# First layer's aggregation: granularity of the handshake between the TensorE sums and the VectorE accumulation

A Trainium2 kernel in raw Bass, reviewed for correctness before it was run.

## The reference

~~~python
import numpy as np
import jax
import jax.numpy as jnp
def _softmax(x, axis=-1):
    return jax.nn.softmax(x, axis=axis)
def _gelu(x):
    return jax.nn.gelu(x, approximate=True)
def _silu(x):
    return jax.nn.silu(x)
def _sigmoid(x):
    return jax.nn.sigmoid(x)
def _layernorm(x, axis=-1, eps=1e-05):
    m = jnp.mean(x, axis=axis, keepdims=True)
    v = jnp.var(x, axis=axis, keepdims=True)
    return (x - m) / jnp.sqrt(v + eps)
def _scatter_add(tgt, idx, src, axis=0):
    return tgt.at[idx].add(src)
def _segment_sum(src, seg, n):
    return jax.ops.segment_sum(src, seg, n)
kernel_name = 'mk_gnn_preln_d2_gnn_r8_42a9e3'
def setup_inputs(seed: int=0):
    np.random.seed(seed)
    _w = jnp.asarray
    def _rec_inputs():
        import jax
        import jax.numpy as jnp
        _gk = jax.random.key(seed)
        x = -0.000202 + 1 * jax.random.normal(jax.random.fold_in(_gk, 1), (6250, 128), jnp.float32)
        _s = jax.random.randint(jax.random.fold_in(_gk, 2), (50000,), 0, 6250, jnp.int32)
        _d = jax.random.randint(jax.random.fold_in(_gk, 3), (50000,), 0, 6250, jnp.int32)
        _loop = jnp.arange(6250, dtype=jnp.int32)
        src = jnp.concatenate([_s, _d, _loop])
        dst = jnp.concatenate([_d, _s, _loop])
        _o = jnp.argsort(dst, stable=True)
        src = src[_o]
        dst = dst[_o]
        edge_attr_64 = 0.000102155 + 1.00015 * jax.random.normal(jax.random.fold_in(_gk, 12), (106250, 64), jnp.float32)
        edge_weight = jax.random.uniform(jax.random.fold_in(_gk, 14), (106250,), jnp.float32, 0.0, 0.999999)
        return (x, src, dst, edge_attr_64, edge_weight)
    x, src, dst, edge_attr_64, edge_weight = _rec_inputs()
    def _L0_gnn_setup():
        import jax, jax.numpy as jnp
        import numpy as np
        N, E, F_IN, H, C = (6250, 100000, 128, 4, 32)
        NEG_SLOPE = 0.2
        key = jax.random.key(seed)
        k1, k2, k3, k4, k5, k6, k7 = jax.random.split(key, 7)
        nodes = jax.random.normal(k1, (N, F_IN), dtype=jnp.float32)
        senders = jax.random.randint(k2, (E,), 0, N, dtype=jnp.int32)
        receivers = jax.random.randint(k3, (E,), 0, N, dtype=jnp.int32)
        W = jax.random.normal(k4, (F_IN, H * C), dtype=jnp.float32) / np.sqrt(F_IN)
        b_lin = jnp.zeros((H * C,), dtype=jnp.float32)
        alpha = jax.random.normal(k5, (1, H, 2 * C), dtype=jnp.float32)
        bias = jnp.zeros((H * C,), dtype=jnp.float32)
        return {'nodes': nodes, 'senders': senders, 'receivers': receivers, 'W': W, 'b_lin': b_lin, 'alpha': alpha, 'bias': bias}
    _L0_gnn_all = _L0_gnn_setup()
    _L0_gnn_in = {k: v for k, v in _L0_gnn_all.items() if k in ('W', 'b_lin', 'alpha', 'bias')}
    del _L0_gnn_all
    def _L1_gnn_setup():
        import jax, jax.numpy as jnp
        import numpy as np
        N_NODES = 12500
        N_EDGES = 62500
        IN_CH = 128
        EDGE_CH = 64
        def _glorot(key, shape):
            fan_in, fan_out = (shape[0], shape[1])
            lim = (6.0 / (fan_in + fan_out)) ** 0.5
            return jax.random.uniform(key, shape, jnp.float32, -lim, lim)
        key = jax.random.key(seed)
        ks = jax.random.split(key, 14)
        x = jax.random.normal(ks[0], (N_NODES, IN_CH), jnp.float32)
        edge_index = jax.random.randint(ks[1], (2, N_EDGES), 0, N_NODES, jnp.int64)
        edge_attr = jax.random.normal(ks[2], (N_EDGES, EDGE_CH), jnp.float32)
        timestamps = jax.random.uniform(ks[3], (N_EDGES,), jnp.float32)
        We1 = _glorot(ks[4], (EDGE_CH, 2 * EDGE_CH))
        be1 = jnp.zeros((2 * EDGE_CH,), jnp.float32)
        We2 = _glorot(ks[5], (2 * EDGE_CH, IN_CH))
        be2 = jnp.zeros((IN_CH,), jnp.float32)
        Wt = _glorot(ks[6], (1, IN_CH))
        bt = jnp.zeros((IN_CH,), jnp.float32)
        Wn1 = _glorot(ks[7], (2 * IN_CH, IN_CH))
        bn1 = jnp.zeros((IN_CH,), jnp.float32)
        Wn2 = _glorot(ks[8], (IN_CH, IN_CH))
        bn2 = jnp.zeros((IN_CH,), jnp.float32)
        return {'x': x, 'edge_index': edge_index, 'edge_attr': edge_attr, 'timestamps': timestamps, 'We1': We1, 'be1': be1, 'We2': We2, 'be2': be2, 'Wt': Wt, 'bt': bt, 'Wn1': Wn1, 'bn1': bn1, 'Wn2': Wn2, 'bn2': bn2}
    _L1_gnn_all = _L1_gnn_setup()
    _L1_gnn_in = {k: v for k, v in _L1_gnn_all.items() if k in ('We1', 'be1', 'We2', 'be2', 'Wt', 'bt', 'Wn1', 'bn1', 'Wn2', 'bn2')}
    del _L1_gnn_all
    return {'x': x, 'src': src, 'dst': dst, 'edge_attr_64': edge_attr_64, 'edge_weight': edge_weight, 'L0_gnn_W': _L0_gnn_in['W'], 'L0_gnn_b_lin': _L0_gnn_in['b_lin'], 'L0_gnn_alpha': _L0_gnn_in['alpha'], 'L0_gnn_bias': _L0_gnn_in['bias'], 'L1_gnn_We1': _L1_gnn_in['We1'], 'L1_gnn_be1': _L1_gnn_in['be1'], 'L1_gnn_We2': _L1_gnn_in['We2'], 'L1_gnn_be2': _L1_gnn_in['be2'], 'L1_gnn_Wt': _L1_gnn_in['Wt'], 'L1_gnn_bt': _L1_gnn_in['bt'], 'L1_gnn_Wn1': _L1_gnn_in['Wn1'], 'L1_gnn_bn1': _L1_gnn_in['bn1'], 'L1_gnn_Wn2': _L1_gnn_in['Wn2'], 'L1_gnn_bn2': _L1_gnn_in['bn2']}
def reference(x, src, dst, edge_attr_64, edge_weight, L0_gnn_W, L0_gnn_b_lin, L0_gnn_alpha, L0_gnn_bias, L1_gnn_We1, L1_gnn_be1, L1_gnn_We2, L1_gnn_be2, L1_gnn_Wt, L1_gnn_bt, L1_gnn_Wn1, L1_gnn_bn1, L1_gnn_Wn2, L1_gnn_bn2):
    import jax
    import jax.numpy as jnp
    def _L0_gnn_ref(nodes, senders, receivers, W, b_lin, alpha, bias):
        import jax, jax.numpy as jnp
        import numpy as np
        N, E, F_IN, H, C = (6250, 100000, 128, 4, 32)
        NEG_SLOPE = 0.2
        n = nodes.shape[0]
        x = nodes @ W + b_lin
        loop = jnp.arange(n, dtype=senders.dtype)
        snd = jnp.concatenate([senders, loop])
        rcv = jnp.concatenate([receivers, loop])
        sent = x[snd]
        recvd = x[rcv]
        feat = jnp.concatenate([sent, recvd], axis=1).reshape(-1, H, 2 * C)
        logits = jnp.sum(feat * alpha, axis=-1)
        logits = jax.nn.leaky_relu(logits, negative_slope=NEG_SLOPE)
        seg_max = jax.ops.segment_max(logits, rcv, num_segments=n)
        e = jnp.exp(logits - seg_max[rcv])
        denom = jax.ops.segment_sum(e, rcv, num_segments=n)
        att = e / denom[rcv]
        msgs = att[:, :, None] * sent.reshape(-1, H, C)
        out = jax.ops.segment_sum(msgs, rcv, num_segments=n)
        out = out.reshape(-1, H * C)
        out = out + bias
        return out
    def _L1_gnn_ref(x, edge_index, edge_attr, timestamps, We1, be1, We2, be2, Wt, bt, Wn1, bn1, Wn2, bn2):
        import jax, jax.numpy as jnp
        import numpy as np
        N_NODES = 12500
        N_EDGES = 62500
        IN_CH = 128
        EDGE_CH = 64
        def _glorot(key, shape):
            fan_in, fan_out = (shape[0], shape[1])
            lim = (6.0 / (fan_in + fan_out)) ** 0.5
            return jax.random.uniform(key, shape, jnp.float32, -lim, lim)
        ts = timestamps[:, None]
        ef = jax.nn.relu(edge_attr @ We1 + be1) @ We2 + be2
        tw = jax.nn.sigmoid(ts @ Wt + bt)
        ef = ef * tw
        row, col = (edge_index[0], edge_index[1])
        combined = jnp.concatenate([x[row], ef], axis=1)
        msg = jax.nn.relu(combined @ Wn1 + bn1) @ Wn2 + bn2
        out = jax.ops.segment_sum(msg, col, num_segments=x.shape[0])
        return out + x
    edge_index = jnp.stack([src, dst])
    h = jnp.maximum(_layernorm(x, axis=-1), 0.0)
    x = x + _L0_gnn_ref(h, src, dst, L0_gnn_W, L0_gnn_b_lin, L0_gnn_alpha, L0_gnn_bias)
    h = jnp.maximum(_layernorm(x, axis=-1), 0.0)
    x = x + _L1_gnn_ref(h, edge_index, edge_attr_64, edge_weight, L1_gnn_We1, L1_gnn_be1, L1_gnn_We2, L1_gnn_be2, L1_gnn_Wt, L1_gnn_bt, L1_gnn_Wn1, L1_gnn_bn1, L1_gnn_Wn2, L1_gnn_bn2)
    return x
_drawn_inputs = setup_inputs
def setup_inputs(seed=0):
    import zlib
    import numpy as np
    out = dict(_drawn_inputs(seed))
    spreads = {'L0_gnn_b_lin': (0.0, 0.1),
     'L0_gnn_bias': (0.0, 0.1),
     'L1_gnn_be1': (0.0, 0.32),
     'L1_gnn_be2': (0.0, 0.1),
     'L1_gnn_bt': (0.0, 0.64),
     'L1_gnn_bn1': (0.0, 0.1),
     'L1_gnn_bn2': (0.0, 0.1)}
    factors = {'edge_weight': 8.0, 'L1_gnn_Wt': 6.954}
    for name, (base, spread) in spreads.items():
        noise = np.random.default_rng([zlib.crc32(name.encode()), seed]).standard_normal(out[name].shape)
        drawn = base * np.exp(spread * noise) if base else spread * noise
        out[name] = jnp.asarray(drawn.astype(out[name].dtype))
    for name, factor in factors.items():
        out[name] = (out[name] * factor).astype(out[name].dtype)
    return out
~~~

## The kernel before

This version passed the check below.

Parts that the change does not touch are left out, as marked.

~~~python
from contextlib import ExitStack
import concourse.bass as bass
from concourse import mybir
from concourse.alu_op_type import AluOpType as ALU
P = 128
N = 6250
E = 106250
CH = 128
EC = 64
HEADS = 4
HC = CH // HEADS
SH = 2
NB = (N + P - 1) // P
NPAD = NB * P
UA = 3
UNITS_A = -(-NB // UA)
X_PARTS = [(0, 1), (1, 2), (2, 4), (4, 6), (6, 8), (8, 11), (11, 14), (14, UNITS_A)]
UB = 4
UNITS = -(-NB // UB)
EARLY = 3
TG = 4
GE = TG * P
RG = 8
HALF = RG // 2
GROUPS = -(-E // (GE * RG)) * RG
TILES = GROUPS * TG
ROUNDS = GROUPS // RG
EPAD = TILES * P
RT = RG * TG
ACCW = (N + P + P - 1) // P * P
BIG = 1.0e38
EPS = 1e-5
LCOL = 5
RW = CH + SH
FW = CH + HEADS
Q4 = P // TG
RING = 3 * RG
SPAN_SIZES = [HALF] + [RG] * (ROUNDS - 1) + [HALF]
SPANS = [(sum(SPAN_SIZES[:r]), z) for r, z in enumerate(SPAN_SIZES)]
TURNS = len(SPANS)
RAW_TURNS = 2
RAW = sum(SPAN_SIZES[:RAW_TURNS]) * TG
WORK = UNITS_A + RAW // UA
ZERO_PARTS = 5
LINE_TILES = [g * TG for g in range(28, GROUPS, 14)]
LINE_STEP = 15
# ... lines 47 to 50 left out
PROJ_SLOTS = 3
LINE_SLOTS = 3
ACT_BATCH = 16
ACT_TURNS = 4
ACT_ROUND = P // ACT_TURNS
ACT_TILES0 = [SPANS[r][0] * TG + 1 for r in range(ACT_TURNS + 2, TURNS, ACT_TURNS)]
EMPTY = range(-(-E // P), TILES)
BATCH = 16
ENDS = [max(0, N - max(0, E - (g + 1) * GE)) // P if g < GROUPS - 1 else NB for g in range(GROUPS)]
FIRST_END = next(g for g in range(GROUPS) if ENDS[g] > 0)
PARTS = GROUPS - FIRST_END
CUTS = [0] + ENDS[FIRST_END:]
assert all(0 < y - x <= TG for x, y in zip(CUTS, CUTS[1:]))
ACT_ROWS = 4
ACT_STEP = P // ACT_ROWS
ACT_TILES = [g * TG for g in range(ACT_STEP + 2, GROUPS, ACT_STEP)]
assert sum(SPAN_SIZES) == GROUPS and all(z % HALF == 0 for z in SPAN_SIZES)
def gnn_layers(nc, a, out, table1, table2, table3):
    fp32, bf16, i32 = mybir.dt.float32, mybir.dt.bfloat16, mybir.dt.int32
    ACT = mybir.ActivationFunctionType
    AX = mybir.AxisListType
    ds = bass.ds
    ctx = ExitStack()
    with ctx:
        ctx.enter_context(nc.allow_non_contiguous_dma(reason="columns of 128 numbers"))
        def sb(name, shape, dt=fp32, st=ctx):
            return st.enter_context(nc.sbuf_tensor(name, shape, dt))
        def sem(name):
            return ctx.enter_context(nc.semaphore(name))
        pair = [ctx.enter_context(nc.psum_tensor(f"pair{n}", [P, 2, 512], fp32)) for n in range(2)]
        upper = [ctx.enter_context(nc.psum_tensor(f"bank{n}", [P, 512], fp32)) for n in range(4, 8)]
        bank = [pair[n // 2][:, n % 2, :] for n in range(4)] + [b[:, :] for b in upper]
        both_sums = [pair[n][:, :, :] for n in range(2)]
        row_sums = [bank[0], bank[2]]
        stat_sums = [bank[1], bank[3]]
        x_rows = sb("x_rows", [P, NB, CH])
# ... lines 87 to 99 left out
        index = sb("index", [P, TILES], i32)
        onehot = sb("onehot", [P, 2, TG, P])
        count = sb("count", [P, NB])
        bn2_all = sb("bn2_all", [P, CH])
        wn2 = sb("wn2", [P, CH])
        first_in, idx_in, dst_in, rel_done = (sem(n) for n in ("first_in", "idx_in", "dst_in", "rel_done"))
        with ExitStack() as st:
            rows0 = sb("rows0", [P, RING * TG, RW], st=st)
            rows_x = sb("rows_x", [P, LINE_SLOTS, RW], st=st)
            line_index = sb("line_index", [1, len(LINE_TILES) * P], i32, st)
            bias_all = sb("bias_all", [P, CH], st=st)
            dst_int = sb("dst_int", [P, TILES], i32, st)
            act_index0 = dst_int[0:1, 0:len(ACT_TILES0) * P]
            first_all = sb("first_all", [P, TILES], i32, st)
            dn = sb("dn", [SH * (RT + 2) - 2, 2, P + 2], i32, st)
# ... lines 115 to 187 left out
            (pen_ready, pen_turned, lg_kept, lg_turned, seg_ready, ends_turned, rows_ready, carry_turned, delta_ready, spread, shift_ready,
             top_ready, w_ready, w_turned, ew_ready, factor_done) = (
                sem(n) for n in ("pen_ready", "pen_turned", "lg_kept", "lg_turned", "seg_ready", "ends_turned", "rows_ready", "carry_turned",
                                 "delta_ready", "spread", "shift_ready", "top_ready", "w_ready", "w_turned", "ew_ready", "factor_done"))
            oh0, scaled0, agg0, acc0 = (sem(n) for n in ("oh0", "scaled0", "agg0", "acc0"))
            half_in = [sem(f"half_in{s}") for s in range(RING // HALF)]
            line_in = [sem(f"line_in{s}") for s in range(LINE_SLOTS)]
            line_index_in = sem("line_index_in")
            act_row_in = [sem(f"act_row_in{s}") for s in range(2)]
# ... lines 197 to 205 left out
            def gathered_until(g):
                own = [n for n in range((g // HALF + 1) * HALF * TG) if n // TG % RING // HALF == g % RING // HALF and n not in LINE_TILES and n not in ACT_TILES0 and n not in EMPTY]
                return 16 * len(own)
            def line_total(j):
                return 16 * P * (j // LINE_SLOTS + 1)
            def row_of(n):
                if n in LINE_TILES:
                    return rows_x[:, LINE_TILES.index(n) % LINE_SLOTS, :]
                if n in ACT_TILES0:
                    return rows_w[:, ACT_TILES0.index(n) % 2, :]
                return rows0[:, n % (RING * TG), :]
            def ring_parts(r):
                n, end = SPANS[r][0] * TG, (SPANS[r][0] + SPANS[r][1]) * TG
                cuts = sorted({n, end, *(x for x in range(n, end) if x % (RING * TG) == 0), *(x + d for x in LINE_TILES + ACT_TILES0 for d in (0, 1) if n <= x + d < end)})
                return list(zip(cuts, cuts[1:]))
            def parts_after(r):
                return (4, 5, 6, 7) if r == TURNS - 1 else ()
            def data_cols(v, r):
                return v.rearrange("o w (h n) -> o w h n", h=SH)[:, :, :, 1:tiles(r) + 1]
            def turned_cols(base, r):
                return bank[6][0:1, base:base + 2 * SH * pitch(r)].rearrange("o (w h n) -> o w h n", w=2, h=SH)[:, :, :, 0:tiles(r)]
            with nc.Block() as block:
                @block.sync
                def _(sp):
                    def load_x(c):
                        u0, u1 = X_PARTS[c]
                        b0, b1 = u0 * UA, min(u1 * UA, NB)
                        sp.dma_start(x_rows[:, b0:b1, :], a["x"][b0 * P:b1 * P, :].rearrange("(b p) c -> p b c", p=P)).then_inc(x_in[c], 16)
                    def halo(r):
                        at = sum(SH * pitch(q) for q in range(r))
                        sp.dma_start(dn[0:lines(r), r % 2, :], a["dst_halo"][at:at + lines(r), :]).then_inc(dn_in[r % 2], 16)
                    regs = [sp.alloc_register(f"line{q}") for q in range(BATCH)]
                    def line(j):
                        if j >= LINE_SLOTS:
                            sp.wait_ge(agg0, LINE_TILES[j - LINE_SLOTS] // TG + 1)
                        for o in range(0, P, BATCH):
                            sp.load(regs, line_index[0:1, j * P + o:j * P + o + BATCH])
                            for q, v in enumerate(regs):
                                row = sp.snap(v, min_val=0, max_val=N - 1)
                                sp.dma_start(rows_x[o + q:o + q + 1, j % LINE_SLOTS, :], table1[ds(row, 1), :]).then_inc(line_in[j % LINE_SLOTS], 16)
                    sp.dma_start(index[:, 0:RAW], a["src_tile"][:, 0:RAW]).then_inc(raw_idx_in, 16)
                    for c in range(len(X_PARTS)):
                        load_x(c)
                    sp.dma_start(index[:, RAW:], a["src_tile"][:, RAW:]).then_inc(idx_in, 16)
                    sp.dma_start(dst_first[:, :], a["dst_first"]).then_inc(first_in, 16)
                    sp.dma_start(dst_int[:, :], a["dst_tile"]).then_inc(dst_in, 16)
                    sp.dma_start(first_all[:, :], a["dst_first"].rearrange("o t -> (o t)").partition_broadcast(P)).then_inc(dst_in, 16)
                    sp.dma_start(bias_all[:, :], a["bias"].partition_broadcast(P)).then_inc(bias_in, 16)
                    sp.dma_start(wn2[:, :], a["Wn2"]).then_inc(w2_in, 16)
                    sp.dma_start(bn2_all[:, :], a["bn2"].partition_broadcast(P)).then_inc(w2_in, 16)
                    sp.dma_start(line_index[:, :], a["src_lines"]).then_inc(line_index_in, 16)
                    halo(0)
                    halo(1)
                    for w in range(UNITS_A):
                        b0, b1 = starts(w), starts(w) + size(w)
                        sp.wait_ge(logits_in, w + 1)
# ... lines 262 to 265 left out
                    sp.dma_start(act_index0, a["src_act0"]).then_inc(act_index0_in, 16)
                    for j in range(len(LINE_TILES)):
                        line(j)
                    sp.wait_ge(w2_in, 32)
                @block.gpsimd
                def _(gp):
                    gp.memset(alpha_bd[:, :], 0.0).then_inc(const_set, 1)
                    gp.iota(iota_int[:, :], pattern=[[1, P]], base=0, channel_multiplier=0).then_inc(iota_done, 1)
                    gp.iota(iota_cint[:, :], pattern=[[1, 1]], base=0, channel_multiplier=1).then_inc(iota_done, 1)
                    gp.memset(ident[:, :], 0.0).then_inc(sel_done, 1)
                    gp.wait_ge(sel_done, 1)
                    gp.affine_select(out=ident[:, :], in_=ident[:, :], compare_op=ALU.not_equal, fill=1.0, base=0,
                                     pattern=[[-1, P]], channel_multiplier=1).then_inc(sel_done, 1)
                    gp.memset(eps_col[:, :], EPS).then_inc(sel_done, 1)
                    gp.wait_ge(raw_idx_in, 16)
                    for n in range(RAW):
                        gp.indirect_dma_start(rows0[:, n, 0:CH], None, a["x"],
                                              bass.IndirectOffsetOnAxis(index[:, n:n + 1], 0)).then_inc(half_in[n // (TG * HALF)], 16)
                    gp.wait_ge(idx_in, 16)
                    gp.wait_ge(table_out, 16 * UNITS_A)
                    for g in range(RAW // TG, GROUPS):
                        if g >= RING:
                            gp.wait_ge(agg0, g - RING + 1)
                        for n in range(g * TG, (g + 1) * TG):
                            if n not in LINE_TILES and n not in ACT_TILES0 and n not in EMPTY:
                                gp.indirect_dma_start(rows0[:, n % (RING * TG), :], None, table1,
                                                      bass.IndirectOffsetOnAxis(index[:, n:n + 1], 0)).then_inc(half_in[g % RING // HALF], 16)
                @block.vector
                def _(dve):
                    regs = [dve.alloc_register(f"first0_{q}") for q in range(HALF * TG)]
                    dve.memset(stat_sums[0][:, :], 0.0).then_inc(set_done, 1)
                    dve.memset(stat_sums[1][:, :], 0.0).then_inc(set_done, 1)
                    dve.memset(select[:, :, :], 0.0).then_inc(set_done, 1)
                    dve.memset(select_w[:, :, :], 0.0).then_inc(set_done, 1)
                    dve.memset(edge_w[:, :, :, SH:SH + 1], 1.0).then_inc(set_done, 1)
                    for z in sizes:
                        dve.memset(pens[z][:, :, :], -BIG).then_inc(set_done, 1)
                        dve.memset(edge_of[z][:, :, :], -BIG).then_inc(set_done, 1)
                        dve.memset(lg_cols[z][:, :], 0.0).then_inc(set_done, 1)
                    dve.wait_ge(set_done, 5 + 3 * len(sizes))
                    for h in range(SH):
                        dve.memset(select[:, h, h * HC:(h + 1) * HC], 1.0).then_inc(set_done, 1)
                        dve.memset(select_w[:, h, h::Q4], 1.0).then_inc(set_done, 1)
                    dve.wait_ge(iota_done, 2)
# ... lines 310 to 401 left out
                        settle()
                        note(dve.scalar_tensor_tensor(top0[0:n, :], tail_pen[0:n, :], bank[7][0:n, 1:2], with_prev[0:n, :], ALU.add, ALU.max))
                        settle()
                        dve.tensor_tensor(shifted[0:n, :], bank[4][0:n, 0:P], top0[0:n, :], ALU.subtract).then_inc(shift_ready, 1)
                        dve.tensor_tensor(weights[0:n, 1, :], top0[0:n, :], ends[0:n, :], ALU.mult).then_inc(top_ready, 1)
                    def first_of(g):
                        dve.load(regs, dst_first[0:1, g * TG:(g + HALF) * TG])
                        return [dve.snap(v, min_val=0, max_val=N) for v in regs]
                    def rescale(r, at):
                        dve.wait_ge(factor_done, 2 * (r + 1))
                        note(dve.tensor_scalar(acc[:, ds(at[0], 1)], acc[:, ds(at[0], 1)], factor[:, 0:1], None, ALU.mult))
                        note(dve.tensor_scalar(acc_w[:, ds(at[0], 1)], acc_w[:, ds(at[0], 1)], factor_w[:, 0:1], None, ALU.mult))
                        settle()
                    def mask(n):
                        dve.tensor_scalar(onehot[:, n // TG % 2, n % TG, :], iota_row[:, :], dst_rel[:, n:n + 1], None, ALU.is_equal).then_inc(oh0, 1)
                    def add(n, v):
                        if n:
                            dve.wait_ge(acc0, n)
                        dve.tensor_tensor(acc2[:, :, ds(v, P)], acc2[:, :, ds(v, P)], both_sums[n // TG % 2][:, :, n % TG * P:(n % TG + 1) * P],
                                          ALU.add).then_inc(acc0, 1)
                    def sum_group(g, at):
                        dve.wait_ge(agg0, g + 1)
                        for t in range(TG):
                            if g + 2 < GROUPS:
                                mask((g + 2) * TG + t)
                            add(g * TG + t, at[t])
                    def clear(q):
                        c0, c1 = ACCW * q // ZERO_PARTS, ACCW * (q + 1) // ZERO_PARTS
                        dve.memset(acc2[0:SH * HC, 0, c0:c1], 0.0).then_inc(zero_done, 1)
                        dve.memset(acc2[:, 1, c0:c1], 0.0).then_inc(zero_done, 1)
                    def maxima(r):
                        penalties(r)
                        clear(0)
                        keep_row_penalties(r)
                        clear(1)
                        scan_rows(r)
                        clear(2)
                        scan_row_ends(r)
                        clear(3)
                        full_maxima(r)
                        clear(4)
                        dve.memset(acc2[SH * HC:, 0, NPAD:], 0.0).then_inc(zero_done, 1)
                    for n in range(2 * TG):
                        mask(n)
                    maxima(0)
# ... lines 447 to 483 left out
                def _(pe):
# ... lines 485 to 488 left out
                    pe.wait_ge(alpha_in, 16 * HEADS)
                    pe.matmul(bank[7][:, P:P + HEADS], w0_t[:, :], alpha_bd[:, :], start=True, stop=True)
                    pe.wait_ge(blin_done, 1)
                    pe.matmul(bank[7][:, P + 8:P + 8 + HEADS], blin_rep[:, :], alpha_bd[:, :], start=True, stop=True).then_inc(wa_done, 1)
                    def turn(w):
                        pe.wait_ge(normed_in, ahead(w + 1))
                        if w >= 2:
                            pe.wait_ge(copied, w - 1)
                        for j in range(size(w)):
                            last = pe.transpose(row_sums[w % 2][:, j * P:(j + 1) * P], normed[:, w % 2, j, :], ident[:, :])
                        last.then_inc(turned, 1)
                    def project(w):
# ... lines 501 to 505 left out
                        for j in range(size(w)):
                            last = pe.matmul(product(w)[:, j, :], feats_t[:, w % 2, j * P:(j + 1) * P], w0_ext[:, 0:width(w)], start=True, stop=True)
                        last.then_inc(projected, 1)
                    for s in range(WORK + 1):
# ... lines 510 to 513 left out
                    def turn_own(w):
# ... lines 515 to 519 left out
                        for j in range(size(w)):
                            last = pe.transpose(row_sums[w % 2][:, j * P:(j + 1) * P], feat[:, starts(w) + j, 0:CH], ident[:, :])
                        last.then_inc(own_t, 1)
                    for w in range(UNITS_A):
# ... lines 524 to 541 left out
                    def turn_carries(r):
                        n = lines(r)
                        pe.wait_ge(rows_ready, 2 * (r + 1))
                        for way in range(2):
                            last = pe.matmul(bank[7][0:n, way:way + 1], runs[SPANS[r][1]][:, way, 2 * way:2 * way + n], ident[0:1, 0:1], start=True, stop=True)
                        last.then_inc(carry_turned, 1)
                    def spread_delta(r):
# ... lines 549 to 554 left out
                        last.then_inc(spread, 1)
                    def turn_weights(r):
                        n, step = lines(r), SH * pitch(r)
                        pe.wait_ge(w_ready, r + 1)
                        pe.transpose(bank[5][:, 0:n], weights[0:n, 0, :], ident[0:n, 0:n])
                        pe.wait_ge(top_ready, r + 1)
                        pe.transpose(bank[5][:, step:step + n], weights[0:n, 1, :], ident[0:n, 0:n]).then_inc(w_turned, 1)
                    def sum_group(r, g):
                        k = g - SPANS[r][0]
                        if k == 0:
                            pe.wait_ge(ew_ready, 2 * (r + 1))
                        pe.wait_ge(oh0, (g + 1) * TG)
                        if g >= 2:
                            pe.wait_ge(acc0, (g - 1) * TG)
                        for t in range(TG):
                            pe.matmul(stat_sums[g % 2][t * Q4:t * Q4 + LCOL, t * P:(t + 1) * P], edge_w[:, r % 2, k * TG + t, :], onehot[:, g % 2, t, :],
                                      start=True, stop=True)
                        if k == 0:
                            spread_delta(r)
                        pe.wait_ge(scaled0, (g + 1) * TG * SH)
                        for t in range(TG):
                            last = pe.matmul(row_sums[g % 2][:, t * P:(t + 1) * P], row_of(g * TG + t)[:, 0:CH], onehot[:, g % 2, t, :], start=True, stop=True)
                        last.then_inc(agg0, 1)
                    turn_penalties(0)
                    turn_logits(0)
                    turn_row_ends(0)
                    turn_carries(0)
                    turn_weights(0)
                    for r in range(1, TURNS + 1):
                        span = groups(r - 1)
                        for k, g in enumerate(span):
                            sum_group(r - 1, g)
                            if r == TURNS:
                                continue
                            if k == 0:
                                turn_penalties(r)
                            if parts_after(r):
                                logits_at, ends_at, carries_at, weights_at = parts_after(r)
                                if k == logits_at:
                                    turn_logits(r)
                                if k == ends_at:
                                    turn_row_ends(r)
                                if k == carries_at:
                                    turn_carries(r)
# ... lines 599 to 606 left out
                def _(act):
# ... lines 608 to 628 left out
                    def keep(w):
# ... lines 630 to 632 left out
                        m = size(w) * P
                        act.copy(feats_t[:, w % 2, 0:m], row_sums[w % 2][:, 0:m]).then_inc(copied, 1)
                    root(0)
                    root(1)
# ... lines 637 to 651 left out
                    def keep_own(w):
                        act.wait_ge(own_t, w + 1)
                        m = size(w) * P
                        act.copy(acc[SH * HC:, starts(w) * P:starts(w) * P + m], row_sums[w % 2][SH * HC:, 0:m]).then_inc(own_in, 1)
                    for w in range(UNITS_A):
                        keep_own(w)
                    act.wait_ge(set_done, 5 + 2 * SH + 3 * len(sizes))
                    def keep_logits(r):
                        if r < RAW_TURNS:
                            act.wait_ge(logits_in, converted(r))
                        for g in groups(r)[::HALF]:
                            act.wait_ge(half_in[g % RING // HALF], gathered_until(g))
                        for n, end in ring_parts(r):
                            o = n - SPANS[r][0] * TG
                            into = lg_cols[SPANS[r][1]][:, :].rearrange("p (h n) -> p h n", h=SH)[:, :, o:o + end - n]
                            if n in LINE_TILES:
                                j = LINE_TILES.index(n)
                                act.wait_ge(line_in[j % LINE_SLOTS], line_total(j))
                                act.copy(into, rows_x[:, j % LINE_SLOTS:j % LINE_SLOTS + 1, CH:RW].rearrange("p t h -> p h t")).then_inc(lg_kept, 1)
                            elif n in ACT_TILES0:
                                j = ACT_TILES0.index(n)
                                act.wait_ge(act_row_in[j % 2], 16 * P * (j // 2 + 1))
                                act.copy(into, rows_w[:, j % 2:j % 2 + 1, CH:RW].rearrange("p t h -> p h t")).then_inc(lg_kept, 1)
                            else:
                                s = n % (RING * TG)
                                act.copy(into, rows0[:, s:s + end - n, CH:RW].rearrange("p t h -> p h t")).then_inc(lg_kept, 1)
                    def halo(r):
# ... lines 679 to 688 left out
                        for kind in range(2):
                            act.copy(edge_w[:, r % 2, 0:tiles(r), kind * (SH + 1):kind * (SH + 1) + SH].rearrange("p t h -> p h t"),
                                     bank[5][:, kind * step:(kind + 1) * step].rearrange("p (h n) -> p h n", h=SH)[:, :, 0:tiles(r)]).then_inc(ew_ready, 1)
                    def factors(r):
                        act.wait_ge(spread, r + 1)
                        act.activation(factor[:, :], bank[4][:, P:P + 1], ACT.Exp).then_inc(factor_done, 1)
                        act.activation(factor_w[:, :], bank[4][:, P + 1:P + 2], ACT.Exp).then_inc(factor_done, 1)
                    def scale_group(r, g):
                        for t in range(TG):
                            for h in range(SH):
                                row = row_of(g * TG + t)[:, h * HC:(h + 1) * HC]
                                act.activation(row, row, ACT.Copy, scale=edge_w[:, r % 2, (g - SPANS[r][0]) * TG + t, h:h + 1]).then_inc(scaled0, 1)
                    regs = [act.alloc_register(f"line0_{q}") for q in range(ACT_BATCH)]
                    def fetch(r):
                        j, k = divmod(r - 1, ACT_TURNS)
                        if r < 1 or j >= len(ACT_TILES0):
                            return
                        if r == 1:
                            act.wait_ge(act_index0_in, 16)
                            act.wait_ge(table_out, 16 * UNITS_A)
                        if k == 0 and j >= 2:
                            act.wait_ge(agg0, ACT_TILES0[j - 2] // TG + 1)
                        for o in range(k * ACT_ROUND, (k + 1) * ACT_ROUND, ACT_BATCH):
                            act.load(regs, act_index0[0:1, j * P + o:j * P + o + ACT_BATCH])
                            for q, v in enumerate(regs):
                                row = act.snap(v, min_val=0, max_val=N - 1)
                                act.dma_start(rows_w[o + q:o + q + 1, j % 2, :], table1[ds(row, 1), :]).then_inc(act_row_in[j % 2], 16)
                    keep_logits(0)
                    for r in range(TURNS):
                        exponentials(r)
                        keep_weights(r)
                        act.wait_ge(ew_ready, 2 * (r + 1))
                        for k, g in enumerate(groups(r)):
                            scale_group(r, g)
                            if k == 0:
                                factors(r)
                                if r == 0:
                                    halo(2)
                            if k == HALF - 1 and r + 3 < TURNS:
                                halo(r + 3)
                            if r == TURNS - 2 and k == parts_after(r + 1)[0]:
                                keep_logits(r + 1)
                        fetch(r)
                        if r < TURNS - 2:
                            keep_logits(r + 1)
        with ExitStack() as st:
# ... lines 735 to 748 left out
            rows = acc_w[:, 0:RG1 * GE].rearrange("p (k t c) -> p k t c", k=RG1, t=TG)
            rows_y = sb("rows_y", [P, LINE_SLOTS, CH], st=st)
            line_index1 = sb("line_index1", [1, len(LINE_TILES1) * P], i32, st)
            rows_z = sb("rows_z", [P, 2, CH], st=st)
# ... lines 753 to 780 left out
            ts_in = [sem(f"ts_in{h}") for h in range(2)]
            line1_in = [sem(f"line1_in{h}") for h in range(LINE_SLOTS)]
            line_index1_in, line_added = sem("line_index1_in"), sem("line_added")
            f_done, o_done, o_out = sem("f_done"), sem("o_done"), sem("o_out")
# ... lines 785 to 820 left out
            with nc.Block() as block:
                @block.sync
                def _(sp):
# ... lines 824 to 841 left out
                    def line(j, o):
                        sp.load(regs, line_index1[0:1, j * P + o:j * P + o + BATCH])
                        for q, v in enumerate(regs):
                            row = sp.snap(v, min_val=0, max_val=N - 1)
                            sp.dma_start(rows_y[o + q:o + q + 1, j % LINE_SLOTS, :], table2[ds(row, 1), :]).then_inc(line1_in[j % LINE_SLOTS], 16)
                    def rows_of(table, u):
                        return table[upto(u) * P:upto(u + 1) * P, :].rearrange("(b p) c -> p b c", p=P)
# ... lines 849 to 860 left out
                    for j, n in enumerate(LINE_TILES1):
                        if j >= LINE_SLOTS:
                            sp.wait_ge(radd, LINE_TILES1[j - LINE_SLOTS] // TG + 1)
                        for b, o in enumerate(range(0, P, BATCH)):
                            if loaded * HALF < GROUPS and (loaded - 1) * HALF <= (j * LINE_STEP + b * LINE_STEP * BATCH // P):
# ... lines 866 to 878 left out
                @block.gpsimd
                def _(gp):
                    def own_term(u):
                        mine = feat[:, blocks(u), 0:SH * HC]
                        gp.wait_ge(cb_ready, 1 if u < EARLY else 2)
                        gp.tensor_tensor(heads(mine), heads(mine), per_head(own_scale, u, SH), ALU.mult).then_inc(owned, 1)
                        gp.wait_ge(owned, u + 1)
                        gp.tensor_tensor(x_rows[:, blocks(u), 0:SH * HC], x_rows[:, blocks(u), 0:SH * HC], mine, ALU.add).then_inc(own, 1)
                    def gather(g, table):
                        for t in range(TG):
                            n = g * TG + t
                            if n not in LINE_TILES1 and n not in ACT_TILES and n not in EMPTY:
                                gp.indirect_dma_start(rows[:, g % RG1, t, :], None, table,
                                                      bass.IndirectOffsetOnAxis(index[:, n:n + 1], 0)).then_inc(gathered[g % RG1], 16)
                    for u in range(UNITS):
                        own_term(u)
                    gp.wait_ge(x1_out, 16 * UNITS)
                    for g in range(RAW1):
                        gather(g, table3)
                    for q in range(PROJ_SLOTS):
                        gp.wait_ge(table1_out[q], 16 * len(range(q, UNITS, PROJ_SLOTS)))
                    for g in range(RAW1, GROUPS):
                        if g >= RG1:
                            gp.wait_ge(radd, g - RG1 + 1)
                        gather(g, table2)
                def skewed(parts, after=None):
# ... lines 905 to 911 left out
                def _(pe):
# ... lines 913 to 931 left out
                    def project(u):
# ... lines 933 to 935 left out
                        for j in range(members(u)):
                            last = pe.matmul(bank[4 + u % 2][:, j * P:(j + 1) * P], turned1[:, u % 2, j * P:(j + 1) * P], wn1a[:, :], start=True, stop=True)
                        last.then_inc(proj1, 1)
                    for u in range(UNITS):
# ... lines 940 to 949 left out
                    def first_product(g):
                        if g % HALF == 0:
                            pe.wait_ge(ea_in[g // HALF % 2], 16 * (g // RG + 1))
                        if g >= 2:
                            pe.wait_ge(r1, g - 1)
                        pe.matmul(bank[g % 2][:, :], we1[:, :], ea[:, g // HALF % 2, edges(g)], start=True, stop=True).then_inc(h1, 1)
                    def second_product(g):
                        pe.wait_ge(r1, g + 1)
                        if g >= 2:
                            pe.wait_ge(efd, g - 1)
                        pe.matmul(bank[2 + g % 2][:, :], we2[:, :], hidden[:, g % 2], start=True, stop=True).then_inc(h2, 1)
                    def third_product(g):
                        pe.wait_ge(efd, g + 1)
# ... lines 963 to 966 left out
                        for t in range(TG):
                            last = pe.matmul(bank[4 + g % 2][:, t * P:(t + 1) * P], ef[:, g % 2, t * P:(t + 1) * P], wn1b[:, :], start=True, stop=True)
                        last.then_inc(z1, 1)
                    def aggregate(g):
# ... lines 971 to 976 left out
                        for t in range(TG):
                            last = pe.matmul(bank[6 + g % 2][:, t * P:(t + 1) * P], msg[:, g % 2, t, :], onehot[:, g % 2, t, :], start=True, stop=True)
                        last.then_inc(agg1, 1)
                    def last_product(s):
# ... lines 981 to 984 left out
                        for j, b in enumerate(range(CUTS[g - FIRST_END], CUTS[g - FIRST_END + 1])):
                            last = pe.matmul(bank[6 + g % 2][:, j * P:(j + 1) * P], acc[:, b * P:(b + 1) * P], wn2[:, :], start=True, stop=True)
                        last.then_inc(f_done, 1)
                    skewed(((0, first_product), (1, second_product), (2, third_product), (3, aggregate)), last_product)
# ... lines 989 to 1065 left out
                def _(dve):
# ... lines 1067 to 1156 left out
                    def masks(g):
                        if g >= 2:
                            dve.wait_ge(agg1, g - 1)
                        for t in range(TG):
                            q = g * TG + t
                            dve.tensor_scalar(onehot[:, g % 2, t, :], iota_row[:, :], dst_rel[:, q:q + 1], None, ALU.is_equal).then_inc(oh1, 1)
                    def gated(g):
                        dve.wait_ge(h2, g + 1)
# ... lines 1165 to 1168 left out
                    def add_sender(g):
# ... lines 1170 to 1184 left out
                        else:
                            dve.wait_ge(line1_in[j % LINE_SLOTS], 16 * P * (j // LINE_SLOTS + 1))
                            dve.tensor_tensor(pre[:, g % 2, 0:1], z[:, 0:1], rows_y[:, j % LINE_SLOTS:j % LINE_SLOTS + 1, :], ALU.add).then_inc(line_added, 1)
                            dve.wait_ge(line_added, j + sum(n < g * TG for n in ACT_TILES) + 1)
                            dve.tensor_tensor(pre[:, g % 2, 1:TG], z[:, 1:TG], rows[:, g % RG1, 1:TG], ALU.add).then_inc(radd, 1)
# ... lines 1190 to 1221 left out
def kernel(**inputs):
# ... lines 1223 to 1237 left out
    feed = {
        "x": padded(arr("x"), (NPAD, CH)),
        "src_tile": np.ascontiguousarray(src.reshape(TILES, P).T),
        "dst_tile": np.ascontiguousarray(dst.reshape(TILES, P).T),
        "src_lines": np.ascontiguousarray(src.reshape(TILES, P)[LINE_TILES]).reshape(1, -1),
        "src_lines1": np.ascontiguousarray(src.reshape(TILES, P)[LINE_TILES1]).reshape(1, -1),
        "src_act": np.ascontiguousarray(src.reshape(TILES, P)[ACT_TILES]).reshape(1, -1),
        "src_act0": np.ascontiguousarray(src.reshape(TILES, P)[ACT_TILES0]).reshape(1, -1),
        "dst_first": np.ascontiguousarray(dst.reshape(TILES, P)[:, 0]).reshape(1, TILES),
        "dst_halo": np.ascontiguousarray(halo),
# ... lines 1248 to 1256 left out
    for name, v in feed.items():
        arrays[f"in_{name}"] = v
        aps[name] = nc.dram_tensor(f"in_{name}", v.shape, mybir.dt.from_np(v.dtype), kind="ExternalInput").ap()
    fp32 = mybir.dt.float32
    out = nc.dram_tensor("out_0", (N, CH), fp32, kind="ExternalOutput").ap()
    table1 = nc.dram_tensor("table1", (NPAD, RW), fp32, kind="Internal").ap()
    table2 = nc.dram_tensor("table2", (NPAD, CH), fp32, kind="Internal").ap()
    table3 = nc.dram_tensor("table3", (NPAD, CH), fp32, kind="Internal").ap()
# ... lines 1265 to 1267 left out
~~~

## The change

The first layer sums scaled sender rows into destination windows, four tiles of 128 edges per group, with TensorE producing the sums and VectorE adding them into `acc2`. The change makes `agg0` count tiles instead of groups: every row matmul increments it, and VectorE waits for its own tile before building the next mask and adding. VectorE can then start on a group's first tile while TensorE still computes the later ones. The ring refill on GpSimd and the row fetches on SyncE and ScalarE still wait for whole groups, so their thresholds are multiplied by `TG`.

~~~diff
--- before.py
+++ after.py
@@ -236,9 +236,9 @@
                         sp.dma_start(dn[0:lines(r), r % 2, :], a["dst_halo"][at:at + lines(r), :]).then_inc(dn_in[r % 2], 16)
                     regs = [sp.alloc_register(f"line{q}") for q in range(BATCH)]
                     def line(j):
                         if j >= LINE_SLOTS:
-                            sp.wait_ge(agg0, LINE_TILES[j - LINE_SLOTS] // TG + 1)
+                            sp.wait_ge(agg0, TG * (LINE_TILES[j - LINE_SLOTS] // TG + 1))
                         for o in range(0, P, BATCH):
                             sp.load(regs, line_index[0:1, j * P + o:j * P + o + BATCH])
                             for q, v in enumerate(regs):
                                 row = sp.snap(v, min_val=0, max_val=N - 1)
@@ -284,9 +284,9 @@
                     gp.wait_ge(idx_in, 16)
                     gp.wait_ge(table_out, 16 * UNITS_A)
                     for g in range(RAW // TG, GROUPS):
                         if g >= RING:
-                            gp.wait_ge(agg0, g - RING + 1)
+                            gp.wait_ge(agg0, TG * (g - RING + 1))
                         for n in range(g * TG, (g + 1) * TG):
                             if n not in LINE_TILES and n not in ACT_TILES0 and n not in EMPTY:
                                 gp.indirect_dma_start(rows0[:, n % (RING * TG), :], None, table1,
                                                       bass.IndirectOffsetOnAxis(index[:, n:n + 1], 0)).then_inc(half_in[g % RING // HALF], 16)
@@ -419,10 +419,10 @@
                             dve.wait_ge(acc0, n)
                         dve.tensor_tensor(acc2[:, :, ds(v, P)], acc2[:, :, ds(v, P)], both_sums[n // TG % 2][:, :, n % TG * P:(n % TG + 1) * P],
                                           ALU.add).then_inc(acc0, 1)
                     def sum_group(g, at):
-                        dve.wait_ge(agg0, g + 1)
                         for t in range(TG):
+                            dve.wait_ge(agg0, g * TG + t + 1)
                             if g + 2 < GROUPS:
                                 mask((g + 2) * TG + t)
                             add(g * TG + t, at[t])
                     def clear(q):
@@ -572,10 +572,10 @@
                         if k == 0:
                             spread_delta(r)
                         pe.wait_ge(scaled0, (g + 1) * TG * SH)
                         for t in range(TG):
-                            last = pe.matmul(row_sums[g % 2][:, t * P:(t + 1) * P], row_of(g * TG + t)[:, 0:CH], onehot[:, g % 2, t, :], start=True, stop=True)
-                        last.then_inc(agg0, 1)
+                            pe.matmul(row_sums[g % 2][:, t * P:(t + 1) * P], row_of(g * TG + t)[:, 0:CH], onehot[:, g % 2, t, :],
+                                      start=True, stop=True).then_inc(agg0, 1)
                     turn_penalties(0)
                     turn_logits(0)
                     turn_row_ends(0)
                     turn_carries(0)
@@ -706,9 +706,9 @@
                         if r == 1:
                             act.wait_ge(act_index0_in, 16)
                             act.wait_ge(table_out, 16 * UNITS_A)
                         if k == 0 and j >= 2:
-                            act.wait_ge(agg0, ACT_TILES0[j - 2] // TG + 1)
+                            act.wait_ge(agg0, TG * (ACT_TILES0[j - 2] // TG + 1))
                         for o in range(k * ACT_ROUND, (k + 1) * ACT_ROUND, ACT_BATCH):
                             act.load(regs, act_index0[0:1, j * P + o:j * P + o + ACT_BATCH])
                             for q, v in enumerate(regs):
                                 row = act.snap(v, min_val=0, max_val=N - 1)
~~~

## The check

The check is the build for the chip, then a run in the instruction-level simulator with its race detector on. The run must end, and the outputs must be finite and agree with the reference within bounds. The ways it can end:

A. it passes
B. a data race: two accesses to the same memory (SBUF, PSUM or DRAM) that nothing orders, a PSUM bank conflict among them
C. a semaphore race: a wait that different increments can meet, or an increment or clear that is not ordered with a wait and can change what the wait sees
D. deadlock or hang: instructions wait on each other for ever, whether the build finds the cycle, the simulator stops, or the run times out
E. NaN or inf turns up in an output or on the way
F. wrong values: finite, but they differ from the reference by more than the check allows
G. a read of memory that was never written or still holds another tile's data, or an access out of bounds
H. the build refuses the kernel: no space, an operand or instruction that the hardware rules do not allow, or a check of the builder such as low-precision accumulation
I. the chip stops the program with an error

## The review, before the run

**Counts on `agg0`.** GROUPS is 26 × 8 = 208 and TG is 4, so `agg0` now ends at 832. `oh0` and `acc0` already reach 832 and `scaled0` reaches 1664, so the range is not new. Only TensorE increments `agg0`, in program order, so each threshold has one meaning.

**Scaled waits.** These three thresholds mean the same moment as before:
- GpSimd: `gp.wait_ge(agg0, TG * (g - RING + 1))` is the end of group g-24.
- SyncE: `TG * (LINE_TILES[j - LINE_SLOTS] // TG + 1)` is the end of the group that read the slot.
- ScalarE: `TG * (ACT_TILES0[j - 2] // TG + 1)` is likewise the end of a group.

Every visible wait on `agg0` was converted. A stale wait in an omitted line would pass too early, which is a small remaining risk.

**Mask reuse.** `mask((g + 2) * TG + t)` overwrites `onehot[:, g % 2, t, :]`. Its readers are the stat matmul and the row matmul of tile t in group g. The row matmul is the later one and makes `agg0` reach g·TG+t+1, which is exactly the new wait. Safe.

**Bytes that `add` reads.** `both_sums[g % 2][:, :, t*P:(t+1)*P]` takes 128 columns from two banks. The stat bank was written by matmuls issued before all row matmuls of the group. The row bank's columns for tile t were written by the matmul just counted. By address, every byte is ready, and the unwritten stat partitions were set to zero at the start.

**Reuse of the pair.** TensorE enters group g+2 only after `pe.wait_ge(acc0, (g - 1) * TG)` with g replaced by g+2, so after all four adds of group g. Safe.

**Deadlock.** Inside a group's row loop TensorE waits for nothing from VectorE. `spread_delta` and `scaled0` come before that loop, as they did. The finer wait only releases VectorE earlier, so no cycle is added.

**PSUM banks: the place that deserves the least trust.** `row_sums = [bank[0], bank[2]]`, and one bank is 512 fp32 columns. All four tiles of a group therefore share one bank, at columns 0, 128, 256 and 384, each over all 128 partitions.

Take g = 0:
1. TensorE finishes tile 0 and `agg0` becomes 1.
2. VectorE passes `dve.wait_ge(agg0, g * TG + t + 1)`, builds a mask, and reads columns 0–127 of bank 0 through `both_sums[0]`.
3. TensorE goes straight on to write columns 128–255 of bank 0, then 256–383, then 384–511, with no wait between them.

Nothing orders the read of tile 0 against the writes of tiles 1 to 3. The same holds for t = 1 and t = 2 in every group; only the last tile's read is clear.

The Trainium skill's PSUM page says that a TensorE write and a VectorE read in the same bank and 32-partition quadrant collide even at disjoint columns, that the hardware does not arbitrate, and that readers mostly get wrong data. It advises guarding by bank, not by address. The stat bank of the pair is not affected, since its matmuls precede the first increment.

The old code had this guard. `last.then_inc(agg0, 1)` released VectorE only after the fourth matmul, and `acc0` kept TensorE out until all four adds were done. The other visible PSUM hand-offs still signal on the last matmul or transpose of each fill. The change keeps the address dependency and drops the bank dependency.

**Numerics and shapes.** Operands and the order of adds are unchanged, and each matmul has `start=True, stop=True`, so no partial sum spans tiles.

A race detector that knows PSUM banks should report VectorE's read of bank 0 against TensorE's next write in the first group. If it compared only byte ranges, the version would pass.

A 0.09, B 0.84, C 0.02, D 0.01, E 0.005, F 0.01, G 0.005, H 0.01, I 0.01

Forecast: B

## The result

The version failed with a data race.

~~~text
PsumBankConflict: PSUM bank conflict (core 0): DVE READ(pair0) and the earlier PE WRITE(pair0) both use PSUM bank 0, partitions 0-31, and nothing orders them: the earlier instruction is PE instruction #267 and engine DVE is only synchronized with PE instructions through #264. Two engines may not access one 2048-byte PSUM bank within the same 32-partition quadrant at the same time, reads included and whether or not their bytes overlap (here partitions 0-127 on PE and 0-127 on DVE): the bank is one single-ported RAM per partition and the hardware does not arbitrate. On trn2 the NEFF runs to completion and NRT reports TRAINIUM_NC_ERROR_TYPE_PSUM_COLLISION (NRT_EXEC_COMPLETED_WITH_ERR, code 1004), a colliding read can return corrupted data and a colliding Activation or DVE write is mostly dropped; measured for every pairing of a PE write, an Activation read or write and a DVE read or write in one block, clean across quadrants and across banks. Order the two with a semaphore wait, or put them on different banks. (neuron-cc's scheduler fences such pairs, in a pass concourse does not run; Tile serializes the accesses to each PSUM bank.)
Prior Instruction I-25276 :  PE Matmult out=[dt.float32@pair0_set+384:[[1024, 128], [1, 128]]] in=[dt.float32@onehot_set+384:[[1024, 128], [1, 128]], dt.float32@rows0_set+390:[[12480, 128], [1, 128]]] start_tensor_calc=True stop_tensor_calc=True tile_size=(128, 128) tile_position=(0, 0)  update:S[agg0]++1
Current Instruction I-15224 : DVE TensorTensor out=[dt.float32@acc2_set:R[DVE_tmp_15211][[12800, 128], [6400, 2], [1, 128]]] in=[dt.float32@acc2_set:R[DVE_tmp_15211][[12800, 128], [6400, 2], [1, 128]], dt.float32@pair0_set:[[1024, 128], [512, 2], [1, 128]]] op=AluOpType.add  update:S[acc0]++1
~~~

## Why

**The fault.** The change moves the signal from the last row matmul of a group to each of the four: `start=True, stop=True).then_inc(agg0, 1)`. It also moves VectorE's wait into the tile loop: `dve.wait_ge(agg0, g * TG + t + 1)`. The four tiles of a group still share one PSUM bank. `row_sums = [bank[0], bank[2]]` gives the group one bank of 512 fp32 columns, and tile t takes columns `t * P:(t + 1) * P`.

**The order of events.** In group 0, TensorE issues four row matmuls into bank 0 with no wait between them. The first raises `agg0` to 1. VectorE's wait for t = 0 is then met, and `add(0, at[0])` reads columns 0–127 of banks 0 and 1 through `both_sums[0]`. Nothing places that read before or after the writes of tiles 1, 2 and 3.

**The message, decoded.**
- The read is `pair0_set:[[1024, 128], [512, 2], [1, 128]]` at offset 0, so it is the add of a tile with t = 0.
- The write is `pair0_set+384` with `onehot_set+384`. Since 384 = 3 × 128, it is t = 3 of an even group.
- The sender rows, the stationary operand, start at `rows0_set+390`. Since 390 = 3 × 130 and `RW` is 130, that is ring slot 3.
- The ring has 96 tiles, so slot 3 belongs to group 0, 24, 48 and so on. Groups 0 to 23 alone contain 24 × 8 = 192 matmuls. With the 2 × 97 + 49 = 243 block transposes and projections ahead of them that makes 435, more than #267. The trip is therefore group 0.
- VectorE is "only synchronized with PE instructions through #264". If the four row matmuls are numbered in a row, tile 0 is #264 and tile 3 is #267. That is exactly what a wait for `agg0` = 1 gives.

The tool names tile 3's write. Tiles 1 and 2 stand in the same relation to this read. The same gap exists for t = 1 and t = 2, and only t = 3 has no later write of its group behind it.

**What is not at fault.** The bytes do not overlap, and the ones VectorE reads were complete. The waits scaled by `TG` in `line`, in the GpSimd ring refill and in `fetch` still mean the end of a whole group; they have no part in the conflict and are needed as long as every matmul increments. The mask's reuse of `onehot` is ordered by the per-tile wait. The stat bank's matmuls were all issued before the group's first increment. On the other side, `pe.wait_ge(acc0, (g - 1) * TG)` still keeps TensorE out of the pair until all four adds are done.

**The repair.** No repair is shown. The smallest one is to make VectorE wait in `sum_group` for `(g + 1) * TG` instead of `g * TG + t + 1`; not run. TensorE's writes to the pair would then be complete before the first add, and the `acc0` wait would stop new ones until the last. That orders the two engines rather than hiding the accesses from the checker. It gives up the overlap of adds with the row matmuls of the same group. Masks could still go out per tile, since they write SBUF only, if the whole-group wait stands ahead of the adds; not run either. Keeping the overlap of the adds would need the tile being read to lie in a different bank from any tile that TensorE may be writing meanwhile.

**Not settled.** The output reports one conflict, so the run does not show whether anything else fails later. It also does not show whether the read and the writes overlapped in simulated time; the message rests on missing order.

## On a chip

The risk is real on a chip: the Trainium skill's PSUM page reports that a TensorE write and a VectorE read in one bank and quadrant at the same time raise `PSUM_COLLISION` even at disjoint columns, and that the reader mostly gets wrong data. Whether these instructions meet in time depends on when VectorE reaches its wait and how long its mask takes against the matmuls that remain, which nothing shown measures.

## The review in hindsight

The forecast was right, and the run confirms its mechanism. The deciding step was to leave byte ranges and ask which bank the tiles share: "All four tiles of a group therefore share one bank, at columns 0, 128, 256 and 384". It followed this with the observation that TensorE writes the other three "with no wait between them". It worked group 0, tile 0 as its example, which is the read the tool stopped on.

It also kept the two dependencies apart. The section on the bytes that `add` reads found every byte ready, and the section on banks still found the order missing.

One detail differs: it expected the report to name "TensorE's next write", and the tool named tile 3's write, the last of the group. That does not change the cause. No real flaw was found.

## What to carry to other kernels

When a signal is made finer, from a group to its parts, check whether the parts share a PSUM bank. An order that covers the bytes is not enough, because two engines may not use one bank and 32-partition quadrant at once even at different columns. Write down what else the coarse signal protected: here the last matmul's increment also said that TensorE had left the bank. Where evacuation is to overlap further matmuls, check that those matmuls write a different bank, or at least a different quadrant, from the one being read; otherwise the reader has to wait until the writer has finished with the bank, or the writer's next write there has to wait for the reader. Check the way back as well: the writer must not return to a bank that is still being read.
